# Two transformer layers with attention, routed experts and ALiBi multi-head attention

A Trainium2 kernel in raw Bass, and a series of changes to it. Each change is traced through the code, then its result is given.

Five engine programs run side by side and are ordered only by explicit semaphores. In the multi-head attention, PE, ACT and DVE each walk `for slot3 in range(FIRST_SLOT, LAST_SLOT)`; `batch_at` and `head_at` decide which step runs in which slot. PE computes scores once in `bank[0]` and `bank[1]` for the row maxima, and again with keys on the partitions in `bank[2]` and `bank[3]` for the exponentials; `bank[4]` takes the weighted values, and `bank[5]`, `bank[6]` and `bank[7]` are shared by the transposes and projections. The pool engine splits q and k into three bf16 parts, and SP's `replicate` and `send_max` bring these parts and the maxima into the ring buffers `qs` and `ks`. Many SBUF buffers are carved from one `arena` whose space is reused from phase to phase.

## The inputs

The reference program's inputs, by name, type and shape:

~~~text
L0_attn_x: float32 [16, 256, 128]
L0_attn_W: float32 [128, 384]
L0_ffn_router_w: float32 [8, 128]
L0_ffn_rg: float32 [8, 128, 512]
L0_ffn_ru: float32 [8, 128, 512]
L0_ffn_rd: float32 [8, 512, 128]
L0_ffn_sg: float32 [128, 1024]
L0_ffn_su: float32 [128, 1024]
L0_ffn_sd: float32 [1024, 128]
L1_attn_in_proj_weight: float32 [384, 128]
L1_attn_in_proj_bias: float32 [384]
L1_attn_out_proj_weight: float32 [128, 128]
L1_attn_out_proj_bias: float32 [128]
L1_ffn_w_red: float32 [128, 16]
L1_ffn_wg: float32 [8, 16]
L1_ffn_w1: float32 [8, 128, 512]
L1_ffn_b1: float32 [8, 512]
L1_ffn_w2: float32 [8, 512, 128]
L1_ffn_b2: float32 [8, 128]
~~~

## The kernel

This version passes the check below. Parts that the changes do not touch are left out, as marked.

~~~python
from contextlib import ExitStack
import numpy as np
import concourse.bass as bass
import concourse.mybir as mybir
F32 = mybir.dt.float32
BF16 = mybir.dt.bfloat16
I32 = mybir.dt.int32
U32 = mybir.dt.uint32
ALU = mybir.AluOpType
ACT = mybir.ActivationFunctionType
AX = mybir.AxisListType.X
P = 128
BATCH, SEQ, D = 16, 256, 128
T = BATCH * SEQ
NT = T // P
QT = SEQ // P
LN_EPS = 1e-5
NEG = -9e15
E0, I0, IS0 = 8, 512, 1024
CAP = 5 * T // 4 // E0
CT = CAP // P
SLOTS = E0 * CAP
HALF = CAP // 2
RMS_EPS = float(np.finfo(np.float32).eps)
GT = 4
NG = NT // GT
BIG = 3e38
NH, HD = 16, 8
SLOPES = [float(np.float32(2.0 ** (-0.5 * (i + 1)))) for i in range(NH)]
MAX_BIAS = 8.0
PARTS = 3
TILE = 32
HG = P // TILE
KROWS = PARTS * PARTS * HD
LIN = KROWS
MROW = LIN + 2 * PARTS
KALL = MROW + PARTS
FULL = 4
CLAMPED = 9
RING = 3
QK_SCALE = float(HD) ** -0.5
E1, I1, GD = 8, 512, 16
TILES = NT + E1
ROW = D + 4
NO_TOKEN = 1 << 20
W_ALL = 2 * I1 + I1 // P + D
EXP_LAG = 25
PRENORM, NORM, TURN, HT, QKV, QK_COPY, VALUES = -21, -18, -14, -13, -10, -9, -4
SPLIT_MAX, TURN_MAX, COPY_MAX = NH + 1, NH + 3, NH + 4
BACK = NH - 1 + EXP_LAG + 5
TURN_0, DIVIDE_0, TURN_1, DIVIDE_1 = BACK, BACK + 1, BACK + 3, BACK + 4
TURN_OUT, COPY_OUT, OUT, RESIDUAL = BACK + 6, BACK + 7, BACK + 9, BACK + 10
FIRST_SLOT, LAST_SLOT = PRENORM, NH * (BATCH - 1) + RESIDUAL + 1
def bf16_parts(value):
    parts, rest = [], np.float32(value)
    for _ in range(PARTS):
        bits = int(np.array(rest, np.float32).view(np.uint32))
        bits = (bits + 0x7FFF + ((bits >> 16) & 1)) & 0xFFFF0000
        part = np.array(bits, np.uint32).view(np.float32)
        parts.append(float(part))
        rest = np.float32(rest - part)
    return parts
SLOPE_PARTS = [bf16_parts(s) for s in SLOPES]
BIAS_PARTS = [len([v for v in SLOPE_PARTS[h] if v]) for h in range(CLAMPED)]
STRIP = [sum(BIAS_PARTS[:h]) for h in range(FULL)] + [sum(BIAS_PARTS[FULL:h]) for h in range(FULL, CLAMPED)]
def bias_from(h, k):
    return 0 if h < FULL else (P * k + int(MAX_BIAS / SLOPES[h]) + 1) // 2 * 2
def batch_at(slot, offset):
    c, r = divmod(slot - offset, NH)
    return c if r == 0 and 0 <= c < BATCH else None
def head_at(slot, offset):
    n = slot - offset
    return n if 0 <= n < NH * BATCH else None
def alive(b, n):
    return not isinstance(b, int) or 0 <= b < n
def pipelined(eng, step, n, lag, peel=2, places=2, ahead=0):
    for b in range(peel):
        step(b, b % places)
    with eng.Fori(peel // places, (n - ahead) // places) as i:
        for k in range(places):
            step(places * i + k, k)
    for b in range(n - ahead, n + lag):
        step(b, b % places)
def build(nc, t):
    ctx = ExitStack()
    with ctx:
        _build(nc, t, ctx)
def _build(nc, t, ctx):
    def sb(name, shape, dt=F32):
        return ctx.enter_context(nc.sbuf_tensor(name, shape, dt))
    def sem(name):
        return ctx.enter_context(nc.semaphore(name))
    bank = [ctx.enter_context(nc.psum_tensor(f"bank{n}", [P, 512], F32)) for n in range(8)]
# ... lines 94 to 140 left out
    ARENA = 37190
    arena = sb("arena", [P, ARENA])
    used = [0]
    def carve(shape, dt=F32):
        n = int(np.prod(shape[1:])) * (2 if dt == BF16 else 4) // 4
        a = arena[:, used[0]:used[0] + n]
        used[0] += n
        assert used[0] <= ARENA, used
        if dt != F32:
            a = a.bitcast(dt)
        if len(shape) > 2:
            names = "abcde"[:len(shape) - 1]
            a = a.rearrange(f"p ({' '.join(names)}) -> p {' '.join(names)}",
                            **{n: m for n, m in zip(names[1:], shape[2:])})
        return a
# ... lines 156 to 190 left out
    send_slot = sb("send_slot", [P, 4, 2], U32)
    after_routed = used[0]
    used[0] = 0
    qs = carve([P, RING, NH, SEQ], BF16)
    ks = carve([P, RING, NH, SEQ], BF16)
    given = carve([P, 2, 2 * QT, D])
    bn3 = carve([P, 2, QT, 6])
# ... lines 198 to 201 left out
    qkf = carve([P, 2, SEQ])
    part = carve([P, 2, PARTS, SEQ], BF16)
    v3 = carve([P, RING, QT, NH, TILE])
    biased = [rt[k].rearrange("p t e -> p (t e)") for k in range(4)]
    nmax3 = carve([P, 2, QT, NH])
    max_rest = carve([P, QT, NH])
    max_part = carve([P, QT, PARTS, NH], BF16)
    max_rows = carve([P, 2, SEQ], BF16)
    oTu = carve([P, NH // HG, SEQ])
    rinv3 = carve([P, QT, NH])
    o3 = carve([P, QT, D])
    oT3 = carve([P, SEQ])
    prT3 = carve([P, 2 * HG, QT, SEQ])
    w_all = carve([P, E1, W_ALL])
    used[0] = max(used[0], after_routed)
    strip_a = carve([P, sum(BIAS_PARTS[:FULL]), SEQ + P], BF16)
    strip_b = carve([P, sum(BIAS_PARTS[FULL:]), SEQ], BF16)
    used[0] = after_routed
    rel = carve([P, SEQ + P])
    bias_f = carve([P, SEQ + P])
    bias_r = carve([P, SEQ + P])
    q_row = carve([P, SEQ], BF16)
    k_row = carve([P, SEQ], BF16)
    one_row = carve([P, SEQ], BF16)
    slope_rows = carve([P, SEQ], BF16)
    used[0] = 0
    h5 = carve([P, 2, GT, D])
    h5T = carve([P, 2, GT * P])
    w_own = carve([P, 4, W_ALL])
    extra = carve([P, NT, 4])
    send5 = carve([P, 4, ROW])
    xr = carve([P, 4, ROW])
    hj = carve([P, 2, D])
    hjT = carve([P, 2, P])
    gj = carve([P, 2, I1 // P, P])
    yj = carve([P, 2, D])
    rj = carve([P, 2, D])
    XC = 4
    x_in = [sem(f"x_in{c}") for c in range(XC)]
# ... lines 241 to 374 left out
    xg_dram = nc.dram_tensor("xg_rows", (SLOTS + 2 * T, D), F32).ap()
    eo_dram = nc.dram_tensor("eo_rows", (SLOTS + 1, D), F32).ap()
    sorted_dram = nc.dram_tensor("sorted_rows", (TILES * P, ROW), F32).ap()
    out_rows = t["out"].rearrange("b s d -> (b s) d")
    part_dram = nc.dram_tensor("qk_parts", (2, 2, PARTS, P, SEQ), BF16).ap()
    def wait_apart(eng, *waits):
        for s, v in waits:
            eng.wait_ge(s, v)
            eng.sem_inc(waits_met, 1)
    block = ctx.enter_context(nc.Block())
    def psum_T(p):
        return bank[0][:, 256 * p:256 * p + 256]
    def psum_V(p):
        return bank[2][:, 256 * p:256 * p + 256]
    @block.sync
    def _(sp):
# ... lines 391 to 412 left out
        def load_weights(e, p):
            if alive(e - 2, E0):
                sp.wait_ge(down_mm, NG + e - 1)
            sp.dma_start(w_eg[:, p], t["L0_ffn_rg"][bass.ds(e, 1)].rearrange("a d f -> d (a f)")).then_inc(ew_in[p], 16)
            sp.dma_start(w_eu[:, p], t["L0_ffn_ru"][bass.ds(e, 1)].rearrange("a d f -> d (a f)")).then_inc(ew_in[p], 16)
            sp.dma_start(w_ed[:, p], t["L0_ffn_rd"][bass.ds(e, 1)].rearrange("a (c f) d -> f (a c) d", f=P)).then_inc(ew_in[p], 16)
# ... lines 419 to 433 left out
        pipelined(sp, load_expert, E0, 3, 4)
        def replicate(c):
            wait_apart(sp, (parts_done, c + 1), *([(qk3_in[(c - 2) % RING], 192 * ((c - 2) // RING + 1))] if c >= 2 else []))
            sp.dma_start(part_dram[c % 2].rearrange("w a p t -> p (w a) t"), part.rearrange("p w a t -> p (w a) t")).then_inc(parts_out[c % 2], 16)
            wait_apart(sp, (parts_out[c % 2], 16 * (c // 2 + 1)), *([(st3_mm, NH * (c - RING + 1))] if c >= RING else []))
            rows = part_dram[c % 2].rearrange("w a (d h) t -> w (a d) h t", d=HD)
            for a in range(PARTS):
                r = PARTS * HD * a
                sp.dma_start(ks[r:r + PARTS * HD, c % RING], rows[1]).then_inc(qk3_in[c % RING], 16)
                for k in range(PARTS):
                    sp.dma_start(qs[r + HD * k:r + HD * k + HD, c % RING], rows[0, HD * a:HD * a + HD]).then_inc(qk3_in[c % RING], 16)
        def send_max(c):
            wait_apart(sp, (max_rows_done, c + 1))
            sp.dma_start(qs[MROW:KALL, c % RING], max_rows[0:PARTS * NH, c % 2]).then_inc(max_in[c % 2], 16)
        for k in range(2):
            sp.wait_ge(eo_out[k], 16 * E0 // 2)
        sp.wait_ge(rows_set, 1)
        for r in range(RING):
            for dst, first, src in ((qs, LIN, q_row), (qs, LIN + PARTS, slope_rows), (ks, LIN, slope_rows),
                                    (ks, LIN + PARTS, k_row), (ks, MROW, one_row)):
                sp.dma_start(dst[first:first + PARTS, r], src[0:PARTS * NH]).then_inc(rows_in, 16)
        replicate(0)
        sp.wait_ge(rows_in, 16 * 5 * RING)
        for n, (name, width) in enumerate((("w1", I1), ("w2", I1), ("b1", I1 // P))):
            at = (0, I1, 2 * I1)[n]
            sp.dma_start(w_all[:, :, at:at + width], t[name]).then_inc(w_all_in, 16)
        sp.dma_start(w_all[:, :, 2 * I1 + I1 // P:W_ALL], t["b2"].partition_broadcast(P)).then_inc(w_all_in, 16)
        for c in range(BATCH):
            if alive(c + 1, BATCH):
                replicate(c + 1)
            send_max(c)
        def sorted_rows(j, p):
            if alive(j - 4, TILES):
                sp.wait_ge(rj_done, j - 3)
            sp.dma_start(xr[:, p], sorted_dram[bass.ds(P * j, P)]).then_inc(xr_in[p], 16)
        for k in range(4):
            sp.wait_ge(sent5[k], 16 * NT // 4)
        pipelined(sp, sorted_rows, TILES, 0, 4, 4)
        for k in range(2):
            sp.wait_ge(stored[k], 16 * TILES // 2)
    @block.gpsimd
    def _(pool):
        nc.gpsimd.memset(ident[:], 0.0).then_inc(const_zero, 1)
        nc.gpsimd.memset(keep[:], 1.0).then_inc(const_zero, 1)
        nc.gpsimd.memset(minus_half[:], -0.5).then_inc(const_zero, 1)
        pool.wait_ge(const_zero, 3)
        nc.gpsimd.affine_select(out=ident[:], in_=ident[:], compare_op=ALU.not_equal, fill=1.0, base=0,
                                pattern=[[-1, P]], channel_multiplier=1).then_inc(const_done, 1)
        nc.gpsimd.affine_select(out=keep[:], in_=keep[:], compare_op=ALU.is_ge, fill=0.0, base=0,
                                pattern=[[-P, QT], [1, SEQ]], channel_multiplier=-1).then_inc(const_done, 1)
        def rsqrt(n):
            pool.wait_ge(var_done, n + 1)
            nc.gpsimd.tensor_tensor(rstd[:], var[:], minus_half[:], ALU.pow).then_inc(rstd_done, 1)
# ... lines 487 to 494 left out
        nc.gpsimd.iota(spare_slot[:], pattern=[[2 * P, NT], [1, 2]], base=SLOTS, channel_multiplier=2,
                       allow_small_or_imprecise_dtypes=True).then_inc(const_done, 1)
        nc.gpsimd.memset(empty_row[:], 0.0).then_inc(empty_set, 1)
        pool.wait_ge(empty_set, 1)
# ... lines 499 to 502 left out
        nc.gpsimd.iota(token_no[:], pattern=[[P, NT]], base=0, channel_multiplier=1,
                       allow_small_or_imprecise_dtypes=True).then_inc(const_done, 1)
        rsqrt(0)
        nc.gpsimd.iota(alibi[:, 0, :], pattern=[[-1, SEQ + P]], base=P, channel_multiplier=1,
                       allow_small_or_imprecise_dtypes=True).then_inc(alibi_done, 1)
        nc.gpsimd.memset(slope_row[:], 0.0).then_inc(slope_set, 1)
        pool.wait_ge(slope_set, 1)
        for h in range(FULL, NH):
            for a, v in enumerate(SLOPE_PARTS[h]):
                if v:
                    nc.gpsimd.memset(slope_row[:, NH * a + h:NH * a + h + 1], v)
        nc.gpsimd.tensor_copy(ident_b[:], ident[:]).then_inc(slope_set, 1)
        rsqrt(1)
        pool.wait_ge(ms_done, 1)
        nc.gpsimd.tensor_tensor(r_rms, r_rms, minus_half[:], ALU.pow).then_inc(rms_done, 1)
        def keep_rows(g, p):
            wait_apart(pool, (h4_done, g + 1))
            nc.gpsimd.tensor_copy(xf[:, bass.ds(GT * g, GT), :], h4[:, p]).then_inc(xf_done, 1)
# ... lines 521 to 538 left out
        def strip(ins):
            strip_steps[0] += 1
            ins.then_inc(strip_step, 1)
            wait_apart(pool, (strip_step, strip_steps[0]))
# ... lines 543 to 568 left out
        def give(c):
            if c >= 2:
                wait_apart(pool, (comb_done, c - 1))
            for u in range(QT):
                nc.gpsimd.tensor_copy(give_slot[:, c % 2, 2 * u:2 * u + 2], slot_back[:, 2 * c + u, :]).then_inc(give_staged, 1)
            wait_apart(pool, (give_staged, 2 * c + 2))
            for j in range(2 * QT):
                nc.gpsimd.indirect_dma_start(out=given[:, c % 2, j, :], out_offset=None, in_=eo_dram,
                                             in_offset=bass.IndirectOffsetOnAxis(ap=give_slot[:, c % 2, j:j + 1], axis=0)).then_inc(given_in[c % 2], 16)
        def root(c):
            pool.wait_ge(var3_done, c + 1)
            nc.gpsimd.tensor_tensor(rstd3[:, c % 2], mv[:, c % 2, :, 2], minus_half[:, 0:QT], ALU.pow).then_inc(rstd3_done, 1)
        def parts(c):
            wait_apart(pool, (qk3_done, c + 1), *([(parts_out[(c - 1) % 2], 16 * ((c - 1) // 2 + 1))] if c >= 1 else []))
            nc.gpsimd.tensor_copy(part[:, :, 0, :], qkf).then_inc(split, 1)
            wait_apart(pool, (split, 3 * c + 1))
            nc.gpsimd.tensor_tensor(qkf, qkf, part[:, :, 0, :], ALU.subtract).then_inc(split, 1)
            wait_apart(pool, (split, 3 * c + 2))
            nc.gpsimd.tensor_copy(part[:, :, 1, :], qkf).then_inc(split, 1)
            wait_apart(pool, (split, 3 * c + 3))
            nc.gpsimd.tensor_tensor(part[:, :, 2, :], qkf, part[:, :, 1, :], ALU.subtract).then_inc(parts_done, 1)
# ... lines 590 to 614 left out
        def store(j, p):
            wait_apart(pool, (rj_done, j + 1))
            nc.gpsimd.indirect_dma_start(out=out_rows, out_offset=bass.IndirectOffsetOnAxis(ap=token[:, p, :], axis=0),
                                         in_=rj[:, p, :], in_offset=None, bounds_check=T - 1,
                                         oob_is_err=False).then_inc(stored[p], 16)
# ... lines 620 to 626 left out
    def hidden_e(p):
        return hidden[:, p].rearrange("p c t -> p (c t)")[:, 0:I0 // P * CAP].rearrange("p (c t) -> p c t", t=CAP)
    def eo_count(e, p):
        return 8 * (e - p)
    @block.vector
    def _(dve):
        def link(ins):
            chain[0] += 1
            ins.then_inc(dve_chain, 1)
            dve.wait_ge(dve_chain, chain[0])
        def norm_stats():
            m0, m1 = stats[:, :, 1], stats[:, :, 4]
            v0, v1 = stats[:, :, 2], stats[:, :, 5]
            link(nc.vector.tensor_tensor(ln_tmp[:, 0, :], m0, m1, ALU.add))
            nc.vector.tensor_scalar(mean[:], ln_tmp[:, 0, :], 0.5, None, ALU.mult)
            link(nc.vector.tensor_tensor(ln_tmp[:, 1, :], m0, m1, ALU.subtract))
            link(nc.vector.tensor_tensor(ln_tmp[:, 2, :], ln_tmp[:, 1, :], ln_tmp[:, 1, :], ALU.mult))
            nc.vector.tensor_tensor(ln_tmp[:, 3, :], v0, v1, ALU.add)
            link(nc.vector.tensor_scalar(ln_tmp[:, 2, :], ln_tmp[:, 2, :], D / 4.0, None, ALU.mult))
            link(nc.vector.tensor_tensor(ln_tmp[:, 3, :], ln_tmp[:, 2, :], ln_tmp[:, 3, :], ALU.add))
            nc.vector.tensor_scalar(var[:], ln_tmp[:, 3, :], 1.0 / D, LN_EPS, ALU.mult,
                                    ALU.add).then_inc(var_done, 1)
# ... lines 649 to 725 left out
        def first_max(values, n, onehot, index, best):
            eq, cand = rt[4], rt[5]
            link(nc.vector.tensor_reduce(best, values, AX, ALU.max))
            link(nc.vector.tensor_tensor(eq, values, best.unsqueeze(2).to_broadcast([P, NT, E0]), ALU.is_equal))
            link(nc.vector.scalar_tensor_tensor(out=cand, in0=eq, scalar=-float(E0), in1=iota_e[:], op0=ALU.mult, op1=ALU.add))
            link(nc.vector.tensor_reduce(index, cand, AX, ALU.min))
            link(nc.vector.tensor_scalar(index, index, float(E0), None, ALU.add))
            link(nc.vector.tensor_tensor(onehot, iota_e[:], index.unsqueeze(2).to_broadcast([P, NT, E0]), ALU.is_equal))
        def ranks(out, counted):
            totals, upto = rt[4], rt[5]
            dve.wait_ge(counted, 1)
            link(nc.vector.tensor_copy(totals, bank[7][:, 256:512].rearrange("p (t e) -> p t e", e=E0)))
            for e in range(E0):
                last = nc.vector.tensor_tensor_scan(upto[:, :, e], ones_t[:], totals[:, :, e], 0.0, ALU.mult, ALU.add)
            link(last)
            link(nc.vector.tensor_tensor(out, upto, totals, ALU.subtract))
            link(nc.vector.tensor_tensor(out, out, bank[7][:, 0:256].rearrange("p (t e) -> p t e", e=E0), ALU.add))
# ... lines 743 to 779 left out
        def product(n, k, out, free):
            dve.wait_ge(sil_done, n + 1)
            if free is not None:
                dve.wait_ge(down_mm, free)
            nc.vector.tensor_tensor(out, sil[:, k, 0:out.shape[1]], bank[4 + k][:, 0:out.shape[1]], ALU.mult).then_inc(hid_done, 1)
        def shared(g, p):
            for c in range(8):
                if alive(g, NG):
                    product(8 * g + c, c % 2, hidden[:, p, c, :], g - 1 if alive(g - 2, NG) else None)
                d, q = g - 1, 1 - p
                if c == 4 and alive(d, NG):
                    dve.wait_ge(down_mm, d + 1)
                    xs = x[:, bass.ds(GT * d, GT), :]
                    nc.vector.tensor_tensor(xs, bank[6 + q][:].rearrange("p (j d) -> p j d", d=D), xs, ALU.add).then_inc(down_read, 1)
        pipelined(dve, shared, NG, 1, 4)
        def routed(s, p):
# ... lines 796 to 834 left out
        def norm3(c):
            dve.wait_ge(rstd3_done, c + 1)
            if c >= 2:
                dve.wait_ge(tr3, c - 1)
            for u in range(QT):
                last = nc.vector.tensor_scalar(h3[:, c % 2, u, :], x[:, 2 * c + u, :], mv[:, c % 2, u, 0:1], rstd3[:, c % 2, u:u + 1],
                                               ALU.subtract, ALU.mult)
            last.then_inc(h3_done, 1)
        def values(c):
            dve.wait_ge(v3_mm, c + 1)
            if c >= RING:
                dve.wait_ge(pv3_mm, NH // HG * (c - RING + 1))
            for u in range(QT):
                last = nc.vector.tensor_tensor(v3[:, c % RING, u, :, 0:HD], bank[6][:, SEQ + D * u:SEQ + D * u + D].rearrange("p (h d) -> p h d", d=HD),
                                               bv[:].rearrange("p (h d) -> p h d", d=HD), ALU.add)
            last.then_inc(v3_done, 1)
        def row_max(n):
            c, h = divmod(n, NH)
            wait_apart(dve, (s3_mm, n + 1), *([(max3_done, n - 1)] if n >= 2 else []))
            if h == 0 and c >= 2:
                dve.wait_ge(max_parts_done, c - 1)
            for u in range(QT):
                last = nc.vector.tensor_tensor_reduce(biased[n % 2 * QT + u], bank[n % 2][:, SEQ * u:SEQ * u + SEQ],
                                                      alibi[:, h, P * (1 - u):P * (1 - u) + SEQ], -1.0, BIG,
                                                      ALU.add, ALU.min, nmax3[:, c % 2, u, h:h + 1])
            last.then_inc(max3_done, 1)
        def max_parts(c):
            wait_apart(dve, (max3_done, NH * (c + 1)), *([(max_tr, c)] if c >= 1 else []))
            nm = nmax3[:, c % 2]
            nc.vector.tensor_copy(max_part[:, :, 0, :], nm).then_inc(max_split, 1)
            dve.wait_ge(max_split, 3 * c + 1)
            nc.vector.tensor_tensor(max_rest, nm, max_part[:, :, 0, :], ALU.subtract).then_inc(max_split, 1)
            dve.wait_ge(max_split, 3 * c + 2)
            nc.vector.tensor_copy(max_part[:, :, 1, :], max_rest).then_inc(max_split, 1)
            dve.wait_ge(max_split, 3 * c + 3)
            nc.vector.tensor_tensor(max_part[:, :, 2, :], max_rest, max_part[:, :, 1, :], ALU.subtract).then_inc(max_parts_done, 1)
        def divide(e, u):
            sums = bank[5][:].rearrange("p (n d) -> p n d", d=TILE)
            dve.wait_ge(ob_tr, QT * e + u + 1)
            nc.vector.reciprocal(rinv3[:, u], sums[:, :, HD]).then_inc(rinv3_done, 1)
            if u == 0 and e >= 1:
                dve.wait_ge(oT3_tr, e)
            dve.wait_ge(rinv3_done, QT * e + u + 1)
            nc.vector.tensor_tensor(o3[:, u].rearrange("p (h d) -> p h d", d=HD), sums[:, :, 0:HD],
                                    rinv3[:, u].unsqueeze(2).to_broadcast([P, NH, HD]), ALU.mult).then_inc(o3_done, 1)
        def residual(e):
            dve.wait_ge(out3_mm, e + 1)
            xs = x[:, QT * e:QT * e + QT, :]
            nc.vector.tensor_tensor(xs, bank[5][:, 0:SEQ].rearrange("p (u d) -> p u d", d=D), xs, ALU.add).then_inc(res3_a, 1)
            dve.wait_ge(res3_a, 2 * e + 1)
            nc.vector.tensor_tensor(xs, xs, bo[:].unsqueeze(1).to_broadcast([P, QT, D]), ALU.add).then_inc(res3_a, 1)
            wait_apart(dve, (res3_a, 2 * e + 2))
            for u in range(QT):
                last = nc.vector.bn_stats(stats[:, 2 * e + u, :], x[:, 2 * e + u, :])
            last.then_inc(res3_done, 1)
        for slot3 in range(FIRST_SLOT, LAST_SLOT):
            n = head_at(slot3, 1)
            if n is not None:
                row_max(n)
            if (c := batch_at(slot3, SPLIT_MAX)) is not None:
                max_parts(c)
            if (c := batch_at(slot3, PRENORM)) is not None:
                prenorm(c)
            if (c := batch_at(slot3, NORM)) is not None:
                norm3(c)
            if (c := batch_at(slot3, VALUES)) is not None:
                values(c)
            if (c := batch_at(slot3, DIVIDE_0)) is not None:
                divide(c, 0)
            if (c := batch_at(slot3, DIVIDE_1)) is not None:
                divide(c, 1)
            if (c := batch_at(slot3, RESIDUAL)) is not None:
                residual(c)
        dve.wait_ge(res3_done, BATCH)
        norm_stats()
        dve.wait_ge(gate_in, 48)
        link(nc.vector.tensor_tensor(wg_all[:], wg_all[:], wg_all[:], ALU.mult))
        nc.vector.tensor_reduce(inv_norm[:], wg_all[:], AX, ALU.add).then_inc(sq_done, 1)
        dve.wait_ge(gate_mm, 1)
        nc.vector.tensor_copy(w_gate[:], bank[7][:, 0:E1]).then_inc(gate_done, 1)
        dve.wait_ge(norm_root, 1)
        link(nc.vector.tensor_scalar(inv_norm[:], inv_norm[:], 1e-4, None, ALU.max))
        link(nc.vector.reciprocal(inv_norm[:], inv_norm[:]))
        dve.wait_ge(rstd_done, 3)
# ... lines 919 to 938 left out
        nc.vector.tensor_copy(picked_b, oh[:, 0]).then_inc(picked5, 1)
        nc.vector.tensor_tensor(less, logits, rs[1].unsqueeze(2).to_broadcast([P, NT, E1]), ALU.subtract).then_inc(less_done, 1)
        ranks(rank, count5_mm)
        counts, first, upto = tile_rs[:, 0], tile_rs[:, 1], tile_rs[:, 2]
# ... lines 943 to 965 left out
        def tile_step(j, p):
            if alive(j, TILES):
                if alive(j - 4, TILES):
                    dve.wait_ge(y_done, j - 3)
                e = dve.value_load(tile_expert[0:1, bass.ds(j, 1)], min_val=0, max_val=E1 - 1)
                nc.vector.tensor_copy(w_own[:, p], w_all[:, bass.ds(e, 1), :].rearrange("p a w -> p (a w)")).then_inc(own_done, 1)
                dve.wait_ge(xr_in[p], 4 * (j - p) + 16)
                if alive(j - 2, TILES):
# ... lines 974 to 977 left out
            if alive(c, TILES):
                dve.wait_ge(down5_mm, c + 1)
                nc.vector.tensor_tensor(yj[:, q2], bank[4 + q2][:, 0:D], w_own[:, q, 2 * I1 + I1 // P:W_ALL], ALU.add).then_inc(y_done, 1)
                if alive(c - 2, TILES):
                    dve.wait_ge(stored[q2], 8 * (c - q2))
# ... lines 983 to 988 left out
    def _(act):
        def step(b, p):
# ... lines 991 to 1000 left out
            if alive(b, BATCH):
                act.wait_ge(tr_done, b + 1)
                if alive(b - 2, BATCH):
                    act.wait_ge(v_mm, b - 1)
                nc.scalar.activation(hT[:, p], psum_T(p), ACT.Copy).then_inc(hT_done, 1)
            if alive(c, BATCH):
                act.wait_ge(pT_tr, c + 1)
                if alive(c - 1, BATCH):
                    act.wait_ge(pv_mm, c)
                nc.scalar.activation(probsT[:].rearrange("p u k -> p (u k)"), bank[5][:], ACT.Copy).then_inc(pT_done, 1)
            if alive(b, BATCH):
                act.wait_ge(qk_mm, b + 1)
                if alive(b - 2, BATCH):
                    act.wait_ge(s_mm, b - 1)
                nc.scalar.activation(qk[:, p].rearrange("p a k -> p (a k)"), bank[1][:], ACT.Copy).then_inc(qk_done, 1)
                act.wait_ge(v_mm, b + 1)
                if alive(b - 2, BATCH):
                    act.wait_ge(pv_mm, b - 1)
                nc.scalar.activation(v[:, p].rearrange("p u d -> p (u d)"), psum_V(p), ACT.Copy).then_inc(v_done, 1)
        pipelined(act, step, BATCH, 2, 4)
        def keep_xT(g, p):
            act.wait_ge(xft_done, g + 1)
            nc.scalar.activation(xfT[:, bass.ds(GT * P * g, GT * P)], xf_tile[:, p], ACT.Copy).then_inc(xfT_done, 1)
        pipelined(act, keep_xT, NG, 0)
        act.wait_ge(d12_done, 1)
        nc.scalar.activation(rs[5], rs[4], ACT.Exp).then_inc(e2_done, 1)
        def silu(n, k, width):
            act.wait_ge(gu_mm, n + 1)
            if not isinstance(n, int) or n >= 2:
                act.wait_ge(hid_done, n - 1)
            nc.scalar.activation(sil[:, k, 0:width], bank[2 + k][:, 0:width], ACT.Silu).then_inc(sil_done, 1)
        def shared(g, p):
            for c in range(8):
                silu(8 * g + c, c % 2, GT * P)
        pipelined(act, shared, NG, 0)
        def routed(s, p):
            if alive(s, E0):
# ... lines 1038 to 1040 left out
                nc.scalar.activation(xgT[:, p, 0:512], bank[0][:], ACT.Copy)
                nc.scalar.activation(xgT[:, p, 512:CAP], bank[1][:, 0:P], ACT.Copy).then_inc(xgT_done, 1)
            e = s - 1
            if alive(e, E0):
# ... lines 1045 to 1047 left out
        def exponent(n):
            act.wait_ge(st3_mm, n + 1)
            if n // HG >= 2:
                act.wait_ge(pv3_mm, n // HG - 1)
            nc.scalar.activation(prT3[:, n % (2 * HG)].rearrange("p k t -> p (k t)"), bank[2 + n % 2][:], ACT.Exp).then_inc(exp3_done, 1)
        def keep_group(g):
            act.wait_ge(pv3_mm, g + 1)
            c, k = divmod(g, NH // HG)
            if k == 0 and c >= 1:
                act.wait_ge(ob_tr, QT * c)
            nc.scalar.activation(oTu[:, k, :], bank[4][:, 0:SEQ], ACT.Copy).then_inc(po_copied, 1)
        def turned(c):
            act.wait_ge(tr3, c + 1)
            if c >= 1:
                act.wait_ge(v3_mm, c)
            nc.scalar.activation(hT3, bank[6][:, 0:SEQ], ACT.Copy).then_inc(hT3_done, 1)
        def copy_qk(c):
            act.wait_ge(qk3_mm, c + 1)
            if c >= 1:
                act.wait_ge(parts_done, c)
            nc.scalar.activation(qkf[:, 0], bank[7][:, 0:SEQ], ACT.Identity, scale=QK_SCALE, bias=bqk[:, 0:1])
            nc.scalar.activation(qkf[:, 1], bank[7][:, SEQ:2 * SEQ], ACT.Identity, bias=bqk[:, 1:2]).then_inc(qk3_done, 1)
        def copy_max(c):
            act.wait_ge(max_tr, c + 1)
            if c >= 2:
                act.wait_ge(max_in[c % 2], 16 * (c // 2))
            nc.scalar.activation(max_rows[0:PARTS * NH, c % 2], bank[7][0:PARTS * NH, 0:P].bitcast(BF16), ACT.Copy).then_inc(max_rows_done, 1)
        def copy_oT(e):
            act.wait_ge(oT3_tr, e + 1)
            if e >= 1:
                act.wait_ge(out3_mm, e)
            nc.scalar.activation(oT3, bank[5][:, 0:SEQ], ACT.Copy).then_inc(oT3_done, 1)
        for slot3 in range(FIRST_SLOT, LAST_SLOT):
            n = head_at(slot3, EXP_LAG + 1)
            if n is not None:
                exponent(n)
            n = head_at(slot3, EXP_LAG + 4)
            if n is not None and n % HG == HG - 1:
                keep_group(n // HG)
            if (c := batch_at(slot3, HT)) is not None:
                turned(c)
            if (c := batch_at(slot3, QK_COPY)) is not None:
                copy_qk(c)
            if (c := batch_at(slot3, COPY_MAX)) is not None:
                copy_max(c)
            if (c := batch_at(slot3, COPY_OUT)) is not None:
                copy_oT(c)
        act.wait_ge(less_done, 1)
        nc.scalar.activation(rt[1], rt[1], ACT.Exp).then_inc(exp5_done, 1)
        def tile_step(j, p):
            if alive(j, TILES):
                act.wait_ge(trj, j + 1)
                if alive(j - 2, TILES):
                    act.wait_ge(up_mm, j - 1)
                nc.scalar.activation(hjT[:, p % 2], bank[p % 2][:, 0:P], ACT.Copy).then_inc(hjT_done, 1)
            c, q, q2 = j - 1, (p - 1) % 4, (p - 1) % 2
            if alive(c, TILES):
                act.wait_ge(up_mm, c + 1)
# ... lines 1106 to 1113 left out
    def _(pe):
# ... lines 1115 to 1186 left out
        def count(counted):
            nc.tensor.matmul(bank[7][:, 0:256], upper[:], picked_b.rearrange("p t e -> p (t e)"), start=True, stop=True)
            nc.tensor.matmul(bank[7][:, 256:512], ones_b[:], picked_b.rearrange("p t e -> p (t e)"),
                             start=True, stop=True).then_inc(counted, 1)
        pe.wait_ge(w_shared_in, 48)
        def gate_up(n, k, width, wg, wu, rhs):
            if not isinstance(n, int) or n >= 2:
                pe.wait_ge(hid_done, n - 1)
            nc.tensor.matmul(bank[2 + k][:, 0:width], wg, rhs, start=True, stop=True)
            nc.tensor.matmul(bank[4 + k][:, 0:width], wu, rhs, start=True, stop=True).then_inc(gu_mm, 1)
        def shared(g, p):
            for c in range(8):
# ... lines 1199 to 1219 left out
        def routed(s, p):
            if alive(s, E0):
# ... lines 1222 to 1224 left out
                for j in range(CT):
                    last = nc.tensor.transpose(bank[j // 4][:, P * (j % 4):P * (j % 4) + P], xg[:, p, j, :], ident[:])
                last.then_inc(xg_tr, 1)
            e, q = s - 1, 1 - p
            for k in range(8):
# ... lines 1230 to 1236 left out
                d = s - 2
                if k == 1 and alive(d, E0):
                    pe.wait_ge(hid_done, 8 * NG + 8 * (d + 1))
                    pe.wait_ge(down_read, NG + d)
                    for j in range(CT):
                        for f in range(I0 // P):
                            last = nc.tensor.matmul(bank[6 + j // 4][:, D * (j % 4):D * (j % 4) + D],
                                                    hidden_e(p)[:, f, P * j:P * j + P], w_ed[:, p, f, :],
                                                    start=(f == 0), stop=(f == I0 // P - 1))
                    last.then_inc(down_mm, 1)
        pipelined(pe, routed, E0, 2, 4)
        pe.wait_ge(w3_in, 80)
        def turn(c):
            pe.wait_ge(h3_done, c + 1)
            if c >= 1:
                pe.wait_ge(v3_done, c)
            for u in range(QT):
                last = nc.tensor.transpose(bank[6][:, P * u:P * u + P], h3[:, c % 2, u, :], ident[:])
            last.then_inc(tr3, 1)
        def project(c):
            pe.wait_ge(hT3_done, c + 1)
            if c >= 1:
                pe.wait_ge(qk3_done, c)
                pe.wait_ge(v3_done, c)
            if c >= 2:
                pe.wait_ge(max_rows_done, c - 1)
            for a in range(2):
                last = nc.tensor.matmul(bank[7][:, SEQ * a:SEQ * a + SEQ], w3[:, D * a:D * a + D], hT3, start=True, stop=True)
            last.then_inc(qk3_mm, 1)
            for u in range(QT):
                last = nc.tensor.matmul(bank[6][:, SEQ + D * u:SEQ + D * u + D], hT3[:, P * u:P * u + P],
                                        w3[:, 2 * D:3 * D], start=True, stop=True)
            last.then_inc(v3_mm, 1)
        def score(n):
            c, h = divmod(n, NH)
            if h == 0:
                pe.wait_ge(qk3_in[c % RING], 192 * (c // RING + 1))
            if n >= 2:
                pe.wait_ge(max3_done, n - 1)
            for u in range(QT):
                last = nc.tensor.matmul(bank[n % 2][:, SEQ * u:SEQ * u + SEQ], qs[0:KROWS, c % RING, h, P * u:P * u + P],
                                        ks[0:KROWS, c % RING, h, :], start=True, stop=True)
            last.then_inc(s3_mm, 1)
        def turn_max(c):
            pe.wait_ge(max_parts_done, c + 1)
            if c >= 1:
                pe.wait_ge(max_rows_done, c)
            pe.wait_ge(qk3_done, min(c + 2, BATCH))
            for u in range(QT):
                last = nc.tensor.transpose(bank[7][0:PARTS * NH, P // 2 * u:P // 2 * u + P // 2].bitcast(BF16),
                                           max_part[:, u].rearrange("p a h -> p (a h)"), ident_b[:])
            last.then_inc(max_tr, 1)
        def score_turned(n):
            c, h = divmod(n, NH)
            if h == 0:
                pe.wait_ge(max_in[c % 2], 16 * (c // 2 + 1))
            if n == 0:
                pe.wait_ge(rows_in, 16 * 5 * RING)
            if n >= 2:
                pe.wait_ge(exp3_done, n - 1)
            for k in range(QT):
                out = bank[2 + n % 2][:, SEQ * k:SEQ * k + SEQ]
                first = bias_from(h, k) if h < CLAMPED else SEQ
                biases = range(BIAS_PARTS[h]) if first < SEQ else ()
                last = nc.tensor.matmul(out, ks[0:KALL, c % RING, h, P * k:P * k + P], qs[0:KALL, c % RING, h, :],
                                        start=True, stop=not biases)
                for a in biases:
                    strip = (strip_a[:, STRIP[h] + a, P * (1 - k):P * (1 - k) + SEQ] if h < FULL else
                             strip_b[:, STRIP[h] + a, first - P * k:SEQ - P * k])
                    last = nc.tensor.matmul(out[:, first:SEQ], ident_b[:], strip, start=False, stop=(a == len(biases) - 1))
            last.then_inc(st3_mm, 1)
        def weigh(g):
            c, k = divmod(g, NH // HG)
            pe.wait_ge(exp3_done, HG * (g + 1))
            if k == 0:
                pe.wait_ge(v3_done, c + 1)
            if g >= 1:
                pe.wait_ge(po_copied, g)
            for u in range(QT):
                for j in range(HG):
                    last = nc.tensor.matmul(bank[4][TILE * j:TILE * j + TILE, 0:SEQ], v3[:, c % RING, u, HG * k + j, :],
                                            prT3[:, (HG * g + j) % (2 * HG), u, :], start=(u == 0), stop=(u == QT - 1))
            last.then_inc(pv3_mm, 1)
        def turn_back(e, u):
            pe.wait_ge(po_copied, NH // HG * (e + 1))
            if u == 0 and e >= 1:
                pe.wait_ge(res3_a, 2 * e - 1)
            if u > 0:
                pe.wait_ge(o3_done, QT * e + u)
            for g in range(NH // HG):
                last = nc.tensor.transpose(bank[5][:, P * g:P * g + P], oTu[:, g, P * u:P * u + P], ident[:])
            last.then_inc(ob_tr, 1)
        def turn_out(e):
            pe.wait_ge(o3_done, QT * (e + 1))
            for u in range(QT):
                last = nc.tensor.transpose(bank[5][:, P * u:P * u + P], o3[:, u, :], ident[:])
            last.then_inc(oT3_tr, 1)
        def project_out(e):
            pe.wait_ge(oT3_done, e + 1)
            for u in range(QT):
                last = nc.tensor.matmul(bank[5][:, D * u:D * u + D], oT3[:, P * u:P * u + P], w_out[:], start=True, stop=True)
            last.then_inc(out3_mm, 1)
        for slot3 in range(FIRST_SLOT, LAST_SLOT):
            n = head_at(slot3, 0)
            if n is not None:
                score(n)
            n = head_at(slot3, EXP_LAG)
            if n is not None:
                score_turned(n)
            n = head_at(slot3, EXP_LAG + 3)
            if n is not None and n % HG == HG - 1:
                weigh(n // HG)
            if (c := batch_at(slot3, TURN)) is not None:
                turn(c)
            if (c := batch_at(slot3, QKV)) is not None:
                project(c)
            if (c := batch_at(slot3, TURN_MAX)) is not None:
                turn_max(c)
            if (c := batch_at(slot3, TURN_0)) is not None:
                turn_back(c, 0)
            if (c := batch_at(slot3, TURN_1)) is not None:
                turn_back(c, 1)
            if (c := batch_at(slot3, TURN_OUT)) is not None:
                turn_out(c)
            if (c := batch_at(slot3, OUT)) is not None:
                project_out(c)
        pe.wait_ge(res3_done, BATCH)
        pe.wait_ge(gate_in, 48)
        nc.tensor.matmul(bank[7][:, 0:E1], w_redT[:], wgT[:], start=True, stop=True).then_inc(gate_mm, 1)
        def route5(g, p):
            if alive(g, NG):
                pe.wait_ge(h5_done, g + 1)
                if alive(g - 2, NG):
                    pe.wait_ge(h5T_done, g - 1)
                for j in range(GT):
                    last = nc.tensor.transpose(bank[p][:, P * j:P * j + P], h5[:, p, j, :], ident[:])
                last.then_inc(tr5, 1)
            c, q = g - 1, 1 - p
            if alive(c, NG):
                if isinstance(c, int) and c == 0:
                    pe.wait_ge(gate_done, 1)
                pe.wait_ge(h5T_done, c + 1)
                for j in range(GT):
                    last = nc.tensor.matmul(bank[6][:, bass.ds(E1 * (GT * c + j), E1)], h5T[:, q, P * j:P * j + P],
                                            w_gate[:], start=True, stop=True)
                last.then_inc(router5_mm, 1)
        pipelined(pe, route5, NG, 1, 4)
        pe.wait_ge(picked5, 1)
        count(count5_mm)
        def tile_step(j, p):
            if alive(j, TILES):
                pe.wait_ge(hj_done, j + 1)
                if alive(j - 2, TILES):
                    pe.wait_ge(hjT_done, j - 1)
                nc.tensor.transpose(bank[p % 2][:, 0:P], hj[:, p % 2], ident[:]).then_inc(trj, 1)
            c, q, q2 = j - 1, (p - 1) % 4, (p - 1) % 2
            if alive(c, TILES):
# ... lines 1394 to 1411 left out
_INS = ["L0_attn_x", "L0_attn_W", "L0_ffn_router_w", "L0_ffn_rg", "L0_ffn_ru", "L0_ffn_rd", "L0_ffn_sg", "L0_ffn_su",
# ... lines 1413 to 1433 left out
OUT_SHAPE = (BATCH, SEQ, D)
def kernel(**inputs):
# ... lines 1436 to 1439 left out
    t = {n: nc.dram_tensor(f"in_{n}", a.shape, mybir.dt.from_np(a.dtype), kind="ExternalInput").ap()
         for n, a in arrays.items()}
    t["out"] = nc.dram_tensor("out_x", OUT_SHAPE, F32, kind="ExternalOutput").ap()
# ... lines 1443 to 1446 left out
~~~

## The check

Each version is built for the chip and then run in the instruction-level simulator with its race detector on. The run must end, and the outputs must be finite and agree with the reference within bounds. A version can fail by a data race (a PSUM bank conflict among them), a semaphore race, a deadlock, NaN or inf, wrong values, a read of memory that it has not written, or a refusal by the build. The simulator fills memory that was never written with NaN and refuses most reads of bytes that still belong to an earlier tile.

## Change 1, to the kernel above

~~~diff
--- before.py
+++ after.py
@@ -37,7 +37,7 @@
 KALL = MROW + PARTS
 FULL = 4
 CLAMPED = 9
-RING = 3
+RING = 4
 QK_SCALE = float(HD) ** -0.5
 E1, I1, GD = 8, 512, 16
 TILES = NT + E1
@@ -45,7 +45,7 @@
 NO_TOKEN = 1 << 20
 W_ALL = 2 * I1 + I1 // P + D
 EXP_LAG = 25
-PRENORM, NORM, TURN, HT, QKV, QK_COPY, VALUES = -21, -18, -14, -13, -10, -9, -4
+PRENORM, NORM, TURN, HT, QKV, QK_COPY, VALUES = -37, -34, -30, -29, -26, -25, -19
 SPLIT_MAX, TURN_MAX, COPY_MAX = NH + 1, NH + 3, NH + 4
 BACK = NH - 1 + EXP_LAG + 5
 TURN_0, DIVIDE_0, TURN_1, DIVIDE_1 = BACK, BACK + 1, BACK + 3, BACK + 4
@@ -212,11 +212,9 @@
     o3 = carve([P, QT, D])
     oT3 = carve([P, SEQ])
     prT3 = carve([P, 2 * HG, QT, SEQ])
-    w_all = carve([P, E1, W_ALL])
     used[0] = max(used[0], after_routed)
     strip_a = carve([P, sum(BIAS_PARTS[:FULL]), SEQ + P], BF16)
     strip_b = carve([P, sum(BIAS_PARTS[FULL:]), SEQ], BF16)
-    used[0] = after_routed
     rel = carve([P, SEQ + P])
     bias_f = carve([P, SEQ + P])
     bias_r = carve([P, SEQ + P])
@@ -225,6 +223,7 @@
     one_row = carve([P, SEQ], BF16)
     slope_rows = carve([P, SEQ], BF16)
     used[0] = 0
+    w_all = carve([P, E1, W_ALL])
     h5 = carve([P, 2, GT, D])
     h5T = carve([P, 2, GT * P])
     w_own = carve([P, 4, W_ALL])
@@ -454,6 +453,12 @@
                 sp.dma_start(dst[first:first + PARTS, r], src[0:PARTS * NH]).then_inc(rows_in, 16)
         replicate(0)
         sp.wait_ge(rows_in, 16 * 5 * RING)
+        replicate(1)
+        for c in range(BATCH):
+            if alive(c + 2, BATCH):
+                replicate(c + 2)
+            send_max(c)
+        sp.wait_ge(st3_mm, NH * BATCH)
         for n, (name, width) in enumerate((("w1", I1), ("w2", I1), ("b1", I1 // P))):
             at = (0, I1, 2 * I1)[n]
             sp.dma_start(w_all[:, :, at:at + width], t[name]).then_inc(w_all_in, 16)
@@ -1258,8 +1263,8 @@
             if c >= 1:
                 pe.wait_ge(qk3_done, c)
                 pe.wait_ge(v3_done, c)
-            if c >= 2:
-                pe.wait_ge(max_rows_done, c - 1)
+            if c >= 3:
+                pe.wait_ge(max_rows_done, c - 2)
             for a in range(2):
                 last = nc.tensor.matmul(bank[7][:, SEQ * a:SEQ * a + SEQ], w3[:, D * a:D * a + D], hT3, start=True, stop=True)
             last.then_inc(qk3_mm, 1)
@@ -1281,7 +1286,7 @@
             pe.wait_ge(max_parts_done, c + 1)
             if c >= 1:
                 pe.wait_ge(max_rows_done, c)
-            pe.wait_ge(qk3_done, min(c + 2, BATCH))
+            pe.wait_ge(qk3_done, min(c + 3, BATCH))
             for u in range(QT):
                 last = nc.tensor.transpose(bank[7][0:PARTS * NH, P // 2 * u:P // 2 * u + P // 2].bitcast(BF16),
                                            max_part[:, u].rearrange("p a h -> p (a h)"), ident_b[:])
~~~

The change sets `RING` to 4, moves the prologue slots earlier, puts `w_all` at the arena's start, and adds a `replicate`/`send_max` loop and an `st3_mm` wait before its loads. Two things are to be checked: whether every `replicate` and `send_max` write to `qs` and `ks` precedes the `w_all` loads, and whether `copy_qk(c + 2)` has read `bank[7]` before `turn_max(c)` overwrites it.

The added loop calls `replicate(c + 2)` and `send_max(c)`; with `replicate(0)` and `replicate(1)` it sends all 16 batches before the loads. The old loop, with `replicate(c + 1)` and `send_max(c)`, is not removed and still stands after them. By then eight odd batches have raised `parts_out[1]` to 8 × 16 = 128.

The old loop starts with `replicate(1)` again. It stores `part` into `part_dram[1]`, then waits for `16 * (c // 2 + 1)` = 16, a count reached long ago. The `ks` DMA from `rows[1]` is issued with that store still in flight, and the Trainium skill ("DMA: Bandwidth & Descriptors") says that one queue does not order two DMAs. The read of `part_dram` races with its write. The `qs` DMA that follows is a second fault, since `qs` lies under `w_all`; it is issued later, so the `ks` read is met first.

On `bank[7]`, `qk3_done` rises once per `copy_qk`, so `min(c + 3, BATCH)` does cover `copy_qk(c + 2)`. The first place decides.

Verdict: it fails with a data race.

Result: the version failed with a data race.

~~~text
RaceCondition: Single-core race (core 0)
READ(qk_parts) without proper synchronization with prior op WRITE(qk_parts) that updates parts_out1 to 144, but this READ only waited on parts_out1 >= 128. Both are SDMA packets (numbered per (queue, engine) ring, over the whole run, in the order their producers registered them): prior is packets on HWDGE queue of SP (qSPDynamicHW) engines 0,1,2,3,4,5,6,7,8,9,10,11,12,13,14,15 (#309 on engine 0); current is packets on HWDGE queue of SP (qSPDynamicHW) engines 0,1,2,3,4,5,6,7,8,9,10,11 (#310 on engine 0): the two DMAs spray these bytes over their engines differently (or the simulator does not kn [cut]
[cut]
~~~

## Change 2, to the kernel above

~~~diff
--- before.py
+++ after.py
@@ -1281,9 +1281,10 @@
             pe.wait_ge(max_parts_done, c + 1)
             if c >= 1:
                 pe.wait_ge(max_rows_done, c)
-            pe.wait_ge(qk3_done, min(c + 2, BATCH))
+            if c >= 2:
+                pe.wait_ge(o3_done, QT * (c - 1))
             for u in range(QT):
-                last = nc.tensor.transpose(bank[7][0:PARTS * NH, P // 2 * u:P // 2 * u + P // 2].bitcast(BF16),
+                last = nc.tensor.transpose(bank[5][0:PARTS * NH, P // 2 * u:P // 2 * u + P // 2].bitcast(BF16),
                                            max_part[:, u].rearrange("p a h -> p (a h)"), ident_b[:])
             last.then_inc(max_tr, 1)
         def score_turned(n):
@@ -1319,9 +1320,8 @@
             last.then_inc(pv3_mm, 1)
         def turn_back(e, u):
             pe.wait_ge(po_copied, NH // HG * (e + 1))
-            if u == 0 and e >= 1:
-                pe.wait_ge(res3_a, 2 * e - 1)
-            if u > 0:
+            pe.wait_ge(max_rows_done, min(e + 2, BATCH))
+            if u > 0 or e >= 1:
                 pe.wait_ge(o3_done, QT * e + u)
             for g in range(NH // HG):
                 last = nc.tensor.transpose(bank[5][:, P * g:P * g + P], oTu[:, g, P * u:P * u + P], ident[:])
@@ -1333,8 +1333,9 @@
             last.then_inc(oT3_tr, 1)
         def project_out(e):
             pe.wait_ge(oT3_done, e + 1)
+            pe.wait_ge(qk3_done, min(e + 4, BATCH))
             for u in range(QT):
-                last = nc.tensor.matmul(bank[5][:, D * u:D * u + D], oT3[:, P * u:P * u + P], w_out[:], start=True, stop=True)
+                last = nc.tensor.matmul(bank[7][:, D * u:D * u + D], oT3[:, P * u:P * u + P], w_out[:], start=True, stop=True)
             last.then_inc(out3_mm, 1)
         for slot3 in range(FIRST_SLOT, LAST_SLOT):
             n = head_at(slot3, 0)
@@ -1352,13 +1353,13 @@
                 project(c)
             if (c := batch_at(slot3, TURN_MAX)) is not None:
                 turn_max(c)
-            if (c := batch_at(slot3, TURN_0)) is not None:
+            if (c := batch_at(slot3, BACK)) is not None:
                 turn_back(c, 0)
-            if (c := batch_at(slot3, TURN_1)) is not None:
+            if (c := batch_at(slot3, BACK + 2)) is not None:
                 turn_back(c, 1)
-            if (c := batch_at(slot3, TURN_OUT)) is not None:
+            if (c := batch_at(slot3, BACK + 4)) is not None:
                 turn_out(c)
-            if (c := batch_at(slot3, OUT)) is not None:
+            if (c := batch_at(slot3, BACK + 6)) is not None:
                 project_out(c)
         pe.wait_ge(res3_done, BATCH)
         pe.wait_ge(gate_in, 48)
~~~

The change edits the PE code so that `turn_max` writes `bank[5]` and `project_out` writes `bank[7]`, with new waits and new slots for the output steps. Two things are to be checked: whether `copy_max` and `residual` read the banks that `turn_max` and `project_out` write, and whether the waits keep `turn_max` and `turn_back` from overwriting each other's unread data in `bank[5]`.

`turn_max` now transposes into `bank[5]`, but `copy_max` still reads `bank[7][0:PARTS * NH, 0:P].bitcast(BF16)`, and `residual` still reads `bank[5]` while `project_out` fills `bank[7]`. `copy_max(0)` runs at slot 20. `project(1)` wrote `bank[7]` at slot 6, and `project(2)` at slot 22 waits for one `max_rows_done`. So `copy_max(0)` reads fp32 queries as bf16: 48 partitions × 128 words, each split in two. The 6,144 low halves are bare mantissa bits, and 254 of the 65,536 patterns are bf16 NaNs, one in 258. NaNs are read from `bank[7]` here; the wrong read in `residual(0)` comes only at slot 55.

In `bank[5]`, `turn_back` waits for `max_rows_done` and for earlier `o3_done` counts. But `turn_out(0)` writes there at slot 49, and `turn_max(2)` at slot 51 waits for `o3_done` 2 and for no count that `copy_oT(0)` raises. `project_out(0)`, which waits for `copy_oT(0)`, follows it in that slot. The transposed `o3` can be overwritten unread, a second fault 31 slots later.

Verdict: it produces NaN or inf.

Result: the version produced NaN or inf.

~~~text
NonfiniteError: bank7 has 24 nan elements, 0.1953125%
~~~

## Change 3, to the kernel above

~~~diff
--- before.py
+++ after.py
@@ -1328,8 +1328,9 @@
             last.then_inc(ob_tr, 1)
         def turn_out(e):
             pe.wait_ge(o3_done, QT * (e + 1))
+            pe.wait_ge(v3_done, min(e + 4, BATCH))
             for u in range(QT):
-                last = nc.tensor.transpose(bank[5][:, P * u:P * u + P], o3[:, u, :], ident[:])
+                last = nc.tensor.transpose(bank[6][:, P * u:P * u + P], o3[:, u, :], ident[:])
             last.then_inc(oT3_tr, 1)
         def project_out(e):
             pe.wait_ge(oT3_done, e + 1)
~~~

The change makes `turn_out` transpose `o3` into `bank[6]` and adds a wait on `v3_done` for up to three batches ahead. Two things are to be checked: whether `turned(e + 4)` has copied what `turn(e + 4)` put in `bank[6]` before `turn_out(e)` writes there, and whether `copy_oT` reads the bank that `turn_out` fills.

`BACK` is 15 + 25 + 5 = 45, so `TURN_OUT` puts `turn_out(0)` at PE slot 51. `turn(4)` stands at 64 - 14 = 50 and fills `bank[6][:, 0:256]`. Its reader `turned(4)` stands at ACT slot 51 and waits for `tr3` 5. The new line asks for `v3_done` 4, which `values(3)` raises; behind that stand `project(3)` and `turned(3)`, one batch short of `turned(4)`. The other PE waits around slot 51 reach no further: `score_turned(26)` asks for `exp3_done` 25, which `exponent(24)` raises at ACT slot 50.

So PE may write `o3` over columns 0 to 255 of `bank[6]` while ACT reads them for batch 4. The Trainium skill ("PSUM — Partial Sum Buffer") counts two engines in one bank and quadrant at once as a collision, and here the unread `h3` transpose can be lost too.

`copy_oT` still reads `bank[5][:, 0:SEQ]`, which `turn_out` no longer fills. That is a second fault, but `copy_oT(0)` waits for `oT3_tr` from the racing transposes, so the race is met first.

Verdict: it fails with a data race.

Result: the version failed with a data race.

~~~text
PsumBankConflict: PSUM bank conflict (core 0): PE WRITE(bank6) and the earlier Activation READ(bank6) both use PSUM bank 6, partitions 0-31, and nothing orders them: the earlier instruction is Activation instruction #295 and engine PE is only synchronized with Activation instructions through #293. Two engines may not access one 2048-byte PSUM bank within the same 32-partition quadrant at the same time, reads included and whether or not their bytes overlap (here partitions 0-127 on Activation and 0-127 on PE): the bank is one single-ported RAM per partition and the hardware does not arbitrate. On trn2 the NEFF runs to completion and NRT reports TRAINIUM_NC_ERROR_TYPE_PSUM_COLLISION (NRT_EXEC_COMPLETED_WITH_ERR, code 1004), a colliding read can return corrupted data and a colliding Activation or DVE write is mostly dropped; measured for every pairing of a PE write, an Activation read or write and a DVE read or write in one block, clean across quadrants and across banks. Order the two with a semaphore wait, or put them on different banks. (neuron-cc's scheduler fences such pairs, in a pass concourse does not run; Tile serializes the accesses to each PSUM bank.)
[cut]
~~~
